# A change to a kernel

A Trainium2 kernel in raw Bass. Each change is traced through the code before it is run; then its result is given, and at the end why.

## The inputs

From the reference program:

~~~python
kernel_name = 'mk_flamingo_gated_d4_seqx_r4_f0add8'
~~~

The reference program's inputs, by name, type and shape:

~~~text
x: float32 [8, 256, 256]
ctx_768: float32 [8, 77, 192]
mask_BxS_bf1: bool [8, 256]
mask_BxS2_bf1: bool [8, 77]
g_xattn: float32 [4]
g_ffn: float32 [4]
L0_xattn_Wq: float32 [256, 128]
L0_xattn_Wk: float32 [192, 128]
L0_xattn_Wv: float32 [192, 256]
L0_xattn_W_film_in: float32 [256, 512]
L0_xattn_b_film_in: float32 [512]
L0_xattn_W_film_out: float32 [256, 512]
L0_xattn_b_film_out: float32 [512]
L0_xattn_g_norm_in: float32 [256]
L0_xattn_b_norm_in: float32 [256]
L0_xattn_g_norm_out: float32 [256]
L0_xattn_b_norm_out: float32 [256]
L0_xattn_g_ffn: float32 [256]
L0_xattn_b_ffn: float32 [256]
L0_xattn_W1: float32 [256, 1024]
L0_xattn_b1: float32 [1024]
L0_xattn_W2: float32 [1024, 256]
L0_xattn_b2: float32 [256]
L0_xattn_log_dt: float32 [256]
L0_xattn_A_re: float32 [256, 64]
L0_xattn_A_im: float32 [256, 64]
L0_xattn_C_re: float32 [256, 64]
L0_xattn_C_im: float32 [256, 64]
L0_xattn_D_skip: float32 [256]
L0_xattn_mod_gate: float32 []
L0_ffn_w_router: float32 [256, 8]
L0_ffn_w1: float32 [8, 256, 1024]
L0_ffn_b1: float32 [8, 1024]
L0_ffn_w2: float32 [8, 1024, 256]
L0_ffn_b2: float32 [8, 256]
L1_xattn_w_q: float32 [256, 1024]
L1_xattn_w_k: float32 [192, 1024]
L1_xattn_w_v: float32 [192, 1024]
L1_xattn_w_out: float32 [1024, 256]
L1_xattn_b_out: float32 [256]
L1_ffn_W1: float32 [8, 256, 1024]
L1_ffn_b1: float32 [8, 1024]
L1_ffn_W2: float32 [8, 1024, 256]
L1_ffn_b2: float32 [8, 256]
L1_ffn_Wr: float32 [256, 8]
L1_ffn_br: float32 [8]
L2_xattn_Wq: float32 [256, 1024]
L2_xattn_Wk: float32 [192, 1024]
L2_xattn_Wv: float32 [192, 1024]
L2_xattn_Wout: float32 [1024, 256]
L2_xattn_bout: float32 [256]
L2_ffn_router_w: float32 [8, 256]
L2_ffn_gate_w: float32 [8, 704, 256]
L2_ffn_up_w: float32 [8, 704, 256]
L2_ffn_down_w: float32 [8, 256, 704]
L3_xattn_Wq: float32 [256, 512]
L3_xattn_Wk: float32 [192, 512]
L3_xattn_Wv: float32 [192, 512]
L3_xattn_Wo: float32 [512, 256]
L3_xattn_bo: float32 [256]
L3_ffn_Wg: float32 [16, 256]
L3_ffn_We_gate: float32 [16, 128, 256]
L3_ffn_We_up: float32 [16, 128, 256]
L3_ffn_We_down: float32 [16, 256, 128]
L3_ffn_Ws_gate: float32 [512, 256]
L3_ffn_Ws_up: float32 [512, 256]
L3_ffn_Ws_down: float32 [256, 512]
L3_ffn_Wsg: float32 [1, 256]
~~~

## The kernel

This version passes the check below. Parts that the changes do not touch are left out, as marked.

~~~python
import math
from contextlib import ExitStack
import concourse.bass as bass
from concourse import mybir
F32 = mybir.dt.float32
F16 = mybir.dt.float16
U32 = mybir.dt.uint32
U8 = mybir.dt.uint8
ALU = mybir.AluOpType
ACT = mybir.ActivationFunctionType
X = mybir.AxisListType.X
P = 128
B, S, D = 8, 256, 256
NT = B * S // P
KD = D // P
G, DV = 77, 192
KC, CP = 2, DV // 2
GA = B * G
EPS = 1e-5
WSCALE = 64.0
INV = 1.0 / WSCALE
NEG = -1.0e30
SLOT = 4096
# ... lines 24 to 26 left out
SIN_SCALE = -6.2831850
ROUND = 12582912.0
# ... lines 29 to 34 stand in the diff
R_FI, R_FO, NR_ = 6, 8, 10
NROW = NR_ * D
C_TRI, C_IOTA, C_K16, C_MASK, C_PH, C_PHR, C_REV, C_SPARE, NCST = 128, 256, 272, 288, 296, 300, 304, 432, 464
DROPPED = 0
C_TOK = C_SPARE
# ... lines 40 to 42 left out
J_X0, J_F0, J_X1, J_X2, J_X3, J_SH, J_E3 = 0, 1, 2, 4, 6, 7, 8
def build(nc, a, out):
    ctx = ExitStack()
    with ctx:
# ... lines 47 to 56 left out
        iota16 = sb("iota16", [P, P], F16)
        less = sb("less", [P, 8, 8])
        tok1 = sb("token_numbers", [P, NT])
        wsp = sb("w_split", [P, 2, 2, SLOT], F16)
# ... lines 61 to 65 left out
        ones = sb("ones16", [P, P], F16)
        tri = sb("tri16", [P, P], F16)
        rev = sb("rev16", [P, P], F16)
        cst = sb("consts", [P, NCST])
        ident, iota = cst[:, 0:P], cst[:, C_IOTA:C_IOTA + 16]
        sc = sb("scalars", [P, 17])
        tg = sb("tanh_gates", [P, 8])
        wgt = sb("expert_weights", [P, NT, 17])
# ... lines 74 to 77 left out
        xn = sb("xn", [P, 4, D])
# ... lines 79 to 86 left out
        ps = ctx.enter_context(nc.psum_tensor("ps", [P, 8, 512], F32))
# ... lines 88 to 93 stand in the diff
                self.at = at
            def f32(self, *dims):
                n = math.prod(dims)
                v = arena[:, self.at:self.at + n]
                self.at += n
                assert self.at <= ARENA, self.at
                return shaped(v, dims)
            def f16(self, *dims):
                n = math.prod(dims)
                v = arena[:, self.at:self.at + n // 2].bitcast(F16)
                self.at += n // 2
                assert self.at <= ARENA, self.at
                return shaped(v, dims)
# ... lines 107 to 117 left out
        s_sto = [sem("piece_stored_0"), sem("piece_stored_1")]
        s_wdb = sem("biases_in_dram")
        s_xnd = sem("normed_rows_stored")
        s_xac = sem("residual_rows_stored")
        s_xr = [sem(f"residual_reloaded_{c}") for c in range(4)]
        s_w = sem("weights_split")
        s_wfree = sem("weights_used")
        s_pst = sem("pool_split_step")
        s_end = [sem(f"stage_end_{e}") for e in ("pe", "act", "dve")]
        s_out = sem("out_stored")
# ... lines 128 to 133 left out
        prog = {"pe": [], "act": [], "dve": []}
# ... lines 135 to 142 left out
        def mm3(out_ap, lhs, rhs, start, stop):
            pe.matmul(out_ap, lhs(0), rhs(0), start=start, stop=False)
            pe.matmul(out_ap, lhs(0), rhs(1), start=False, stop=False)
            return pe.matmul(out_ap, lhs(1), rhs(0), start=False, stop=stop)
        def bcast(v, n):
            return v.unsqueeze(1).to_broadcast([v.shape[0], n, v.shape[1]])
# ... lines 149 to 155 left out
        class Norm:
# ... lines 157 to 161 left out
            def __init__(self, name, src, keep=None, affine=None, reloads=0, route=None):
                self.src, self.keep, self.affine, self.reloads, self.route = src, keep, affine, reloads, route
                self.rs = Norm.stat_runs
                Norm.stat_runs += 1
                self.rt = None
# ... lines 167 to 238 left out
            def act_tiles(self):
                with act.Fori(0, NT // 4) as i:
                    for k in range(4):
# ... lines 242 to 244 left out
                        act.activation(xT[:, 0, :, bass.ds(t * P, P)], ps[:, k, 0:D].rearrange("p (c n) -> p c n", c=KD),
                                       ACT.Copy).then_inc(self.hi, 1)
        def norm_stage(n, stage):
# ... lines 248 to 252 left out
            if n.route is None:
                prog["dve"].append(lambda: barrier(dve, 2, stage))
# ... lines 255 to 260 stand in the diff
        route_sems = [sem("route_" + n) for n in ("logits_ready", "exp_arg_ready", "exp_ready", "chosen_ready",
# ... lines 262 to 264 left out
        class Route:
            def __init__(self, name, layer):
                self.layer = layer
# ... lines 268 to 313 stand in the diff
                dve.tensor_scalar(self.nt, self.nt, ROUND, None, ALU.add)
# ... lines 315 to 317 left out
                dve.tensor_scalar(self.nt, self.nt, ROUND, None, ALU.subtract)
# ... lines 319 to 341 stand in the diff
                    dve.tensor_scalar(tel, iota16[0:1, 0:NTILE], 7.0, None, ALU.min)
# ... lines 343 to 345 left out
                    dve.tensor_scalar(tef, tef, den[0:1, 2:3], None, ALU.mult)
# ... lines 347 to 353 stand in the diff
                dve.drain()
                dve.scalar_tensor_tensor(self.tlo, self.thi, -float(P), self.slot, ALU.mult, ALU.add)
                dve.drain()
                for c in range(4):
# ... lines 358 to 385 stand in the diff
                for h, to in enumerate((self.oh_tok, self.oh_hi)):
                    wv = self.wh[:, h].rearrange("p t k -> p (t k)").unsqueeze(2).to_broadcast([P, 2 * NT, GATHERS])
                    dve.tensor_tensor(to, self.oh_hi, wv, ALU.mult)
                dve.drain().then_inc(self.s_wr, 1)
# ... lines 390 to 393 left out
            def logits(self, t, norm):
                E, c0 = self.E, self.col
                pe.wait_ge(norm.free, norm.rt + t + 1 + 4)
                for c in range(KD):
                    m = mm3(ps[:, 4, t * E:(t + 1) * E], lambda h: xT[:, h, c, t * P:(t + 1) * P],
# ... lines 399 to 422 stand in the diff
                    for h, weighted in enumerate((self.oh_tok, self.oh_hi)):
                        m = pe.matmul(ps[:, 5, 0:GATHERS], self.oh_lo[:, n, :], weighted[:, n, :],
# ... lines 425 to 444 stand in the diff
                dve.drain()
# ... lines 446 to 457 left out
                s, t2 = self.s[:, :, 0:ne], self.t[:, :, 0:ne]
# ... lines 459 to 465 left out
                else:
                    io = bcast(iota[:, 0:ne], NT)
                    dve.tensor_tensor(s, io, self.ixf[:, :, 0:1].to_broadcast([P, NT, ne]), ALU.is_equal)
                    dve.tensor_tensor(t2, io, self.ixf[:, :, 1:2].to_broadcast([P, NT, ne]), ALU.is_equal)
# ... lines 470 to 479 stand in the diff
                if layer == 2:
# ... lines 481 to 488 left out
                dve.drain()
# ... lines 490 to 512 stand in the diff
        Q = TOK // P
        class Ffn:
            def __init__(self, name, job, pairs, cols, act_fn, up, down, gated, bias1, b2_row,
                         weight, dst, each=False, area=0, single=False, experts=None, before=None):
# ... lines 517 to 673 left out
        class Sorted:
# ... lines 675 to 764 left out
            def added(self, eng):
                for c in range(2):
                    eng.wait_ge(self.s_st[c], 32 * (self.loads[c] + (NTILE + 1 - c) // 2))
            def sp_part(self, sp, hook):
                sp.wait_ge(s_end[2], self.norm.stage)
                sp.dma_start(xacc[0:B * S].rearrange("(t p) d -> p t d", p=P), x[:]).then_inc(s_xac, 16)
                if self.layer == 0:
                    sp.dma_start(xacc[B * S:B * S + TROWS].rearrange("(t p) d -> p t d", p=P), x[:, 0:2, :]).then_inc(s_xac, 16)
                for c in range(4):
                    sp.wait_ge(self.norm.xn, self.norm.rt + 4 * c + 4)
# ... lines 775 to 780 stand in the diff
                    k = t % 2
                    e = sp.value_load(self.route.te[0:1, t:t + 1], min_val=0, max_val=7)
                    src = wd[self.layer][bass.ds(e, 1)].rearrange("e p n -> (e p) n")
                    if t >= 2:
                        sp.wait_ge(self.s_act, self.units + self.NH * (t - 1))
                    sp.dma_start(self.wf[:, k, 0:n1], src[:, 0:n1]).then_inc(self.s_w1[k], 16)
                    if t >= 2:
                        sp.wait_ge(self.s_hfree, self.units + self.NH * (t - 1))
                    sp.dma_start(self.wf[:, k, n1:n1 + n2], src[:, n1:n1 + n2]).then_inc(self.s_w2[k], 16)
# ... lines 790 to 792 left out
        class SortedPE:
            def __init__(self, F):
                self.F, self.slot_weights = F, F.route.pe_slot_weights
# ... lines 796 to 835 left out
            def __init__(self, F):
                self.F, self.slot_weights = F, nothing
# ... lines 838 to 856 left out
            def __init__(self, F):
                self.F, self.slot_weights = F, F.route.dve_slot_weights
# ... lines 859 to 880 left out
        class SortedPool:
            def __init__(self, F, pool):
                self.F, self.pool = F, pool
# ... lines 884 to 910 left out
            def add(self, t):
                F, pool = self.F, self.pool
                k = t % 2
                pool.wait_ge(F.s_y, F.tiles + t + 1 + 2)
                if t == 0:
                    pool.wait_ge(F.route.s_row, F.layer + 1)
                    pool.wait_ge(s_xac, 16 * (F.layer + 2))
                else:
                    pool.wait_ge(F.s_st[1 - k], 32 * (F.loads[1 - k] + (t + 1) // 2))
                    pool.memset(spare[:, 62:63], 0.0).then_inc(F.s_yf, 1)
                for q in range(2):
                    n = 2 * t + q
# ... lines 923 to 928 stand in the diff
            def __init__(self, name, jobq, jobk, inner, dh, layer, merged, before=None):
# ... lines 930 to 971 left out
            def events(self, T):
# ... lines 973 to 993 left out
                if T < last and self.merged and g % 2 == 0:
                    if g > 0 and b + 1 < B:
                        ev.append(("q", b + 1, g // 2 - 1))
                    elif g == 0 and b > 0:
                        ev.append(("q", b, G_ // 2 - 1))
# ... lines 999 to 1005 stand in the diff
                G_ = self.G
# ... lines 1007 to 1135 left out
        class AttnPE:
            def __init__(self, A):
                self.A = A
            def event(self, k, b, g, i):
                A = self.A
                T, U = b * A.G + g + i * A.G, b * A.G + g
# ... lines 1142 to 1202 left out
            def __init__(self, A):
                self.A = A
# ... lines 1205 to 1238 left out
            def __init__(self, A):
                self.A = A
# ... lines 1241 to 1291 left out
            def __init__(self, A, sp):
                self.A, self.sp = A, sp
# ... lines 1294 to 1316 left out
            def pe_part():
                for j in sorted({A.jobq, A.jobk}):
                    pe.wait_ge(s_w, j + 1)
                if not A.merged:
                    pe.wait_ge(A.s_z, 1)
                A.walk(pe.Fori, AttnPE(A))
                pe.drain().then_inc(s_wfree, len({A.jobq, A.jobk}))
                barrier(pe, 0, stage)
            def act_part():
                if not A.merged:
                    act.wait_ge(A.s_z, 1)
                A.walk(act.Fori, AttnACT(A))
                barrier(act, 1, stage)
# ... lines 1330 to 1487 left out
            def pe_part(self):
                pe.wait_ge(self.s_t, 1)
                for g in range(D // 8):
                    l = self.e2[:, 8 * g:8 * g + 8, :].rearrange("p d a -> p (d a)")
                    r = self.e1[:, 8 * g:8 * g + 8, :].rearrange("p d a -> p (d a)")
                    m = pe.matmul(ps[:, g // 4, (g % 4) * P:(g % 4 + 1) * P], l, r, start=True, stop=True)
                    if g % 4 == 3:
                        m.then_inc(self.s_k, 1)
# ... lines 1496 to 1508 left out
        rows = L0.f32(NROW)
        TG, TR = 4, 4
# ... lines 1511 to 1514 left out
        def row(n, w=D):
# ... lines 1516 to 1560 left out
            def pe_part(self):
                pe.wait_ge(s_w, J_X0 + 1)
                pe.wait_ge(self.s_z, 1)
                self.walk(pe.Fori, self.pe_step)
# ... lines 1565 to 1614 left out
            def act_part(self):
                act.wait_ge(self.s_z, 1)
                self.walk(act.Fori, self.act_step)
# ... lines 1618 to 1755 left out
            def __init__(self):
                self.s_t = [sem(f"toeplitz_loaded_{r}") for r in range(TR)]
                self.s_tfree = credit("toeplitz_used", TR)
                self.s_y = sem("conv_full")
                self.s_yfree = credit("conv_bank_free", TR)
# ... lines 1761 to 1858 left out
        prog["act"].append(last0.act_stats)
# ... lines 1860 to 1866 stand in the diff
            prog["pe"].append(r.pe_part)
            if layer == 3:
                finish_stage()
            return r
        def experts(F, dense=None):
            def act_part():
                F.walk(act.Fori, SortedACT(F))
                F.added(act)
                for c in range(4):
                    act.dma_start(x[:, 4 * c:4 * c + 4, :], xacc[4 * c * P:4 * (c + 1) * P].rearrange("(t p) d -> p t d", p=P))\
                        .then_inc(s_xr[c], 16)
# ... lines 1878 to 1891 left out
        def ffn(f):
            prog["dve"].append(f.dve_part)
            prog["act"].append(f.act_part)
            prog["pe"].append(f.pe_part)
        by_expert = lambda t, e, j: wgt[:, bass.ds(t, 1), bass.ds(e, 1)].rearrange("p a b -> p (a b)")
        e0 = Sorted("moe0", [P] * 8, ACT.Relu, False, route(0))
# ... lines 1898 to 1902 left out
        e1 = Sorted("moe1", [P] * 8, ACT.Gelu, False, route(1))
# ... lines 1904 to 1909 left out
        e2 = Sorted("moe2", cols2, ACT.Silu, True, route(2), before=e0)
        experts(e2)
        finish_stage()
# ... lines 1913 to 1928 stand in the diff
                self.src, self.rows, self.n, self.job, self.at = src, rows_, n, job, at
                self.first, self.last, self.dram = first, last, dram
                self.number = len(pieces)
                self.staged = sum(p.dram is not None for p in pieces)
                self.last_of_group = False
                pieces.append(self)
        pieces = []
        def job_pieces(job, parts):
            r = []
            for n, (src, rows_, at) in enumerate(parts):
                w = src.shape[1]
                r.append(Piece(src, rows_, w, job=job, at=at, first=n == 0, last=n == len(parts) - 1).number)
            return r
# ... lines 1942 to 1958 left out
        STREAM = job_pieces(J_X0, [(a["wx0"][:, 0:1280], P, 0), (a["wx0"][:, 1280:2304], P, 1280), (a["wx0c"], CP, 2304)])
# ... lines 1960 to 1965 left out
        BESIDE = {}
        BESIDE[a1] = expert_pieces("we1", 1, full_cuts)
# ... lines 1968 to 1970 left out
        BESIDE[a2] = expert_pieces("we2", 2, [(0, 1408), (1408, 2816), (2816, 4096)])
        STREAM += [a2, e2]
# ... lines 1973 to 1984 stand in the diff
                if n >= 2:
                    sp.wait_ge(s_pc, n - 1)
                sp.dma_start(raw[0:p.rows, n % 2, 0:p.n], p.src).then_inc(s_raw[n % 2], 16)
            def store(n):
                if n < 0 or pieces[n].dram is None:
                    return
                p = pieces[n]
                sp.wait_ge(s_pc, n + 1)
                sp.dma_start(p.dram.rearrange("p (h n) -> p h n", h=2), stg[:, p.staged % 2, :, 0:p.n].bitcast(F32))\
                    .then_inc(s_sto[p.staged % 2], 16)
# ... lines 1995 to 2049 left out
        def _(sp):
# ... lines 2051 to 2067 left out
            def biases():
# ... lines 2069 to 2072 left out
                cols = [wd[l][:, :, (N1[l] + 4096) // 2:(N1[l] + 4352) // 2] for l in range(2)]
                for l in range(2):
                    b1v = b1c[:, 8 + 64 * l:72 + 64 * l].rearrange("p (e n) -> p e n", e=8)
                    sp.dma_start(wd[l][:, :, 2048:2056].rearrange("e p n -> p e n"), b1v).then_inc(s_wdb, 16)
                    sp.dma_start(cols[l].rearrange("e p n -> p e n"), zeros.rearrange("p (e n) -> p e n", e=8)).then_inc(s_wdb, 16)
                sp.wait_ge(s_wdb, 64)
                for l in range(2):
                    for h in range(2):
                        sp.dma_start(cols[l][:, 32 * h, :], b2s[1 + 8 * l:9 + 8 * l, h].bitcast(F32)).then_inc(s_wdb, 16)
            load, store = sp_piece(sp)
# ... lines 2083 to 2102 stand in the diff
                    load(step_)
                    store(step_ - 1)
                    if pieces[step_].last_of_group:
# ... lines 2106 to 2113 stand in the diff
            pool.memset(dsk[:], 0.0).then_inc(s_zero, 1)
# ... lines 2115 to 2140 left out
            def film_rows():
# ... lines 2142 to 2151 left out
                step(pool.tensor_tensor(frow[32:33], frr[32:33, 2 * D:6 * D], frow[32:33], ALU.subtract))
# ... lines 2153 to 2159 stand in the diff
                    for n in BESIDE[step_]:
# ... lines 2161 to 2166 left out
        def _(_pe):
# ... lines 2168 to 2171 left out
        def _(_act):
# ... lines 2173 to 2176 left out
        def _(_dve):
# ... lines 2178 to 2185 left out
    def kp(w, rows=P):
# ... lines 2187 to 2189 left out
        return c(np.concatenate(parts, axis=-1))
    cst = np.zeros((P, NCST), np.float32)
# ... lines 2192 to 2243 left out
~~~

## The check

Each version is built for the chip and then run in the instruction-level simulator with its race detector on. The run must end, and the outputs must be finite and agree with the reference within bounds. A version can fail by a data race, a semaphore race, a deadlock, NaN or inf, wrong values, a read of memory that it has not written, or a refusal by the build. The simulator fills memory that was never written with NaN and refuses most reads of bytes that still belong to an earlier tile. The race detector takes semaphore waits and drains, with what follows from them, as order. Queue order serves between TensorE's matmuls and transposes, except in the row-tile case below; on another engine it does not order a compute instruction's write after an earlier compute instruction's read, whatever the distance. It also counts as data races, when nothing orders them, two engines on one PSUM bank and 32-partition quadrant, reads included; two matmuls from different row tiles of one tiling mode into one bank and quadrant; and two Pool instructions in which different Q7 cores both read or both write the same 16 partitions, the cores being counted from each operand's start partition. A wait on an engine's compute instruction covers its earlier compute instructions. Most reads of SBUF or PSUM bytes last written under another tensor's name are refused, padding included.

## Change 1, to the kernel above

~~~diff
--- before.py
+++ after.py
@@ -29,6 +29,7 @@
 CAPACITY = int(1.5 * B * S * 2 / 8)
 TROWS, NTILE = 256, 23
 GATHERS = NTILE * TROWS // P
+STEPS3 = 24
 N1, N2 = (4112, 4112, 5632), (4352, 4352, 3072)
 KROW = 384
 R_GIN, R_BIN, R_GF, R_BF, R_GOUT, R_BOUT = range(6)
@@ -88,6 +89,8 @@
         kdram = nc.dram_tensor("s4_kernel", [D, KROW, 2], F16, kind="Internal").ap()
         xnd = nc.dram_tensor("normed_rows", [B * S, D], F32, kind="Internal").ap()
         xacc = nc.dram_tensor("residual_rows", [B * S + TROWS, D], F32, kind="Internal").ap()
+        wd3 = nc.dram_tensor("split_experts_3", [16, P, 768], F32, kind="Internal").ap()
+        y2d = nc.dram_tensor("expert_rows_3", [2 * B * S + P, D], F32, kind="Internal").ap()
         wd = [nc.dram_tensor(f"split_experts_{l}", [8, P, (N1[l] + N2[l]) // 2], F32, kind="Internal").ap() for l in range(3)]
         class Area:
             def __init__(self, at=0):
@@ -255,6 +258,7 @@
                 prog["act"].append(lambda: barrier(act, 1, stage))
                 prog["pe"].append(lambda: barrier(pe, 0, stage))
         ROUTE_END = 3072
+        ROUTE3_END = 4608
         WORK = ROUTE_END
         WSLOT = WORK + 5120
         ONEHOT = WSLOT + 8704
@@ -268,46 +272,48 @@
                 self.col, self.E = ROUTERS[layer]
                 self.full, self.arg, self.ex, self.sel, self.pos, self.s_te, self.s_oh, self.s_tk, self.s_ls, self.s_ix, \
                     self.s_wr, self.s_wl, self.s_row = route_sems
-                E = self.E
+                ne = self.ne = 16 if layer == 3 else 8
+                self.rows_, self.nt_, self.cols_ = (P, 2 * STEPS3, 2 * STEPS3) if layer == 3 else (TROWS, NTILE, GATHERS)
+                ntile, cols = self.nt_, self.cols_
                 ar = Area()
                 self.L = ar.f32(NT, 17)
                 self.mx = ar.f32(NT, 8)
                 self.ix = ar.f32(NT, 8)
                 self.ixf = ar.f32(NT, 2)
-                self.io = ar.f32(16)
                 self.e = ar.f32(NT, 17)
                 self.s = ar.f32(NT, 16)
                 self.t = ar.f32(NT, 16)
                 self.h = ar.f16(NT, 16)
                 self.den = ar.f32(NT)
-                if layer < 3:
-                    self.oh = ar.f32(NT, 2, 8)
-                    self.pr = ar.f32(NT, 2, 8)
-                    self.pos2 = ar.f32(NT, 8)
-                    self.slot = ar.f32(NT, 2)
-                    self.thi = ar.f32(NT, 2)
-                    self.tlo = ar.f32(NT, 2)
-                    self.w2 = ar.f32(NT, 2)
-                    self.wh = ar.f16(2, NT, 2)
-                    self.row = ar.f32(GATHERS)
-                    self.pad = ar.f32(NTILE, 2)
-                    self.to = ar.f32(GATHERS).bitcast(U32)
-                    self.wsl = ar.f32(GATHERS)
-                    self.nt, self.base, self.cum = (ar.f32(8) for _ in range(3))
-                    self.c88 = ar.f32(8, 8)
-                    self.cmp = ar.f32(NTILE, 8)
-                    self.tef, self.tel = ar.f32(NTILE + 1), ar.f32(NTILE + 1)
-                    self.te = ar.f32(NTILE + 1).bitcast(U32)
-                    self.ids = ar.f32(GATHERS).bitcast(U32)
-                    assert ar.at <= ROUTE_END
-                    onehot = Area(ONEHOT)
-                    self.oh_lo = onehot.f16(2 * NT, P)
-                    self.oh_hi = onehot.f16(2 * NT, GATHERS)
-                    self.oh_tok = onehot.f16(2 * NT, GATHERS)
+                self.oh = ar.f32(NT, 2, ne)
+                self.pr = ar.f32(NT, 2, ne)
+                self.pos2 = ar.f32(NT, ne)
+                self.slot = ar.f32(NT, 2)
+                self.thi = ar.f32(NT, 2)
+                self.tlo = ar.f32(NT, 2)
+                self.w2 = ar.f32(NT, 2)
+                self.wh = ar.f16(2, NT, 2) if layer < 3 else None
+                self.row = ar.f32(cols)
+                self.pad = ar.f32(cols)
+                self.to = ar.f32(cols).bitcast(U32)
+                self.wsl = ar.f32(cols) if layer < 3 else None
+                self.nt, self.base, self.cum = (ar.f32(ne) for _ in range(3))
+                self.c88 = ar.f32(ne, ne)
+                self.cmp = ar.f32(ntile, ne)
+                self.tef, self.tel = ar.f32(ntile + 1), ar.f32(ntile + 1)
+                self.te = ar.f32(ntile + 1).bitcast(U32)
+                self.ids = ar.f32(cols).bitcast(U32)
+                self.less = less[:] if layer < 3 else ar.f32(16, 16)
+                assert ar.at <= (ROUTE3_END if layer == 3 else ROUTE_END), ar.at
+                onehot = Area(ONEHOT)
+                self.oh_lo = onehot.f16(2 * NT, P)
+                self.oh_hi = onehot.f16(2 * NT, cols)
+                self.oh_tok = onehot.f16(2 * NT, cols)
+                self.end = onehot.at
             def tiles(self):
-                layer, den = self.layer, self.den
-                total = ps[:, 5, NT * 8:NT * 8 + 8]
-                dve.tensor_scalar(self.nt, total, 1.0 / TROWS, (TROWS - 1.0) / TROWS - 0.5 + 0.5 / TROWS, ALU.mult, ALU.add)
+                layer, den, ne, rows_, ntile, cols = self.layer, self.den, self.ne, self.rows_, self.nt_, self.cols_
+                total = ps[:, 5, NT * ne:NT * ne + ne]
+                dve.tensor_scalar(self.nt, total, 1.0 / rows_, (rows_ - 1.0) / rows_ - 0.5 + 0.5 / rows_, ALU.mult, ALU.add)
                 if layer == 1:
                     dve.tensor_reduce(den[:, 1:2], total, X, ALU.add)
                 dve.drain()
@@ -319,23 +325,23 @@
                 if layer == 1:
                     dve.tensor_copy(fits[:, 1:2], den[0:1, 2:3])
                 dve.drain()
-                dve.tensor_tensor(self.c88, bcast(self.nt, 8), less[:], ALU.mult)
+                dve.tensor_tensor(self.c88, bcast(self.nt, ne), self.less, ALU.mult)
                 dve.drain()
                 dve.tensor_reduce(self.base, self.c88, X, ALU.add)
                 dve.drain()
-                pos = ps[:, 5, 0:NT * 8].rearrange("p (t e) -> p t e", t=NT)
+                pos = ps[:, 5, 0:NT * ne].rearrange("p (t e) -> p t e", t=NT)
                 dve.tensor_tensor(self.cum, self.base, self.nt, ALU.add)
-                dve.scalar_tensor_tensor(self.pos2, bcast(self.base, NT), float(TROWS), pos, ALU.mult, ALU.add)
-                dve.drain()
-                nth = iota16[0:1, 0:NTILE].unsqueeze(2).to_broadcast([1, NTILE, 8])
-                dve.tensor_tensor(self.cmp[0:1], bcast(self.cum[0:1], NTILE), nth, ALU.is_le)
-                dve.tensor_tensor(self.pr, self.oh, self.pos2.unsqueeze(2).to_broadcast([P, NT, 2, 8]), ALU.mult)
-                dve.drain()
-                tef, tel = self.tef[0:1, 0:NTILE], self.tel[0:1, 0:NTILE]
+                dve.scalar_tensor_tensor(self.pos2, bcast(self.base, NT), float(rows_), pos, ALU.mult, ALU.add)
+                dve.drain()
+                nth = iota16[0:1, 0:ntile].unsqueeze(2).to_broadcast([1, ntile, ne])
+                dve.tensor_tensor(self.cmp[0:1], bcast(self.cum[0:1], ntile), nth, ALU.is_le)
+                dve.tensor_tensor(self.pr, self.oh, self.pos2.unsqueeze(2).to_broadcast([P, NT, 2, ne]), ALU.mult)
+                dve.drain()
+                tef, tel = self.tef[0:1, 0:ntile], self.tel[0:1, 0:ntile]
                 dve.tensor_reduce(tef, self.cmp[0:1], X, ALU.add)
                 dve.tensor_reduce(self.slot, self.pr, X, ALU.add)
                 dve.drain()
-                dve.tensor_scalar(tef, tef, 7.0, None, ALU.min)
+                dve.tensor_scalar(tef, tef, ne - 1.0, None, ALU.min)
                 dve.tensor_scalar(self.thi, self.slot, 1.0 / P, 0.5 / P - 0.5, ALU.mult, ALU.add)
                 dve.drain()
                 if layer == 1:
@@ -347,7 +353,7 @@
                     dve.drain()
                     dve.tensor_tensor(tef, tef, tel, ALU.add)
                     dve.drain()
-                dve.tensor_copy(self.te[0:1, 0:NTILE], tef)
+                dve.tensor_copy(self.te[0:1, 0:ntile], tef)
                 dve.tensor_scalar(self.thi, self.thi, ROUND, None, ALU.add)
                 dve.drain().then_inc(self.s_te, 1)
                 dve.tensor_scalar(self.thi, self.thi, ROUND, None, ALU.subtract)
@@ -358,28 +364,38 @@
                     n = slice(8 * c, 8 * c + 8)
                     hi, lo = (v[:, 4 * c:4 * c + 4, :].rearrange("p t k -> p (t k)").unsqueeze(2)
                               for v in (self.thi, self.tlo))
-                    dve.tensor_tensor(self.oh_hi[:, n, :], bcast(iota16[:, 0:GATHERS], 8),
-                                      hi.to_broadcast([P, 8, GATHERS]), ALU.is_equal)
+                    dve.tensor_tensor(self.oh_hi[:, n, :], bcast(iota16[:, 0:cols], 8),
+                                      hi.to_broadcast([P, 8, cols]), ALU.is_equal)
                     dve.tensor_tensor(self.oh_lo[:, n, :], bcast(iota16[:], 8), lo.to_broadcast([P, 8, P]), ALU.is_equal)
                     dve.drain().then_inc(self.s_oh, 1)
             def lists(self):
-                ids, w = ps[:, 6, 0:GATHERS], wgt[:, :, 0:8].unsqueeze(2).to_broadcast([P, NT, 2, 8])
+                ne, cols = self.ne, self.cols_
+                ids, w = ps[:, 6, 0:cols], wgt[:, :, 0:ne].unsqueeze(2).to_broadcast([P, NT, 2, ne])
                 dve.tensor_tensor(self.oh, self.oh, w, ALU.mult)
                 dve.drain()
                 dve.tensor_reduce(self.w2, self.oh, X, ALU.add)
                 dve.drain()
                 dve.wait_ge(self.s_ls, self.layer + 1)
                 dve.tensor_scalar(self.row, ids, 1.0, 0.0, ALU.subtract, ALU.max)
-                dve.tensor_scalar(self.pad.rearrange("p t q -> p (t q)"), ids, 0.0, None, ALU.is_equal)
+                dve.tensor_scalar(self.pad, ids, 0.0, None, ALU.is_equal)
                 dve.drain()
                 dve.tensor_copy(self.ids, self.row)
                 dve.drain().then_inc(self.s_ix, 1)
+                spare_rows = cst[:, C_TOK + NT:C_TOK + NT + 2]
+                if self.layer == 3:
+                    dve.tensor_scalar(self.tef[:, 0:1], spare_rows[:, 0:1], float(B * S), None, ALU.add)
+                    dve.drain()
+                    dve.scalar_tensor_tensor(self.row, self.pad, self.tef[:, 0:1], self.row, ALU.mult, ALU.add)
+                    dve.drain()
+                    dve.scalar_tensor_tensor(self.to, ps[:, 6, 64:64 + cols], float(B * S), self.row, ALU.mult, ALU.add)
+                    dve.drain().then_inc(self.s_wr, 1)
+                    return
                 dve.tensor_scalar(self.w2, self.w2, 1024.0, None, ALU.mult)
-                spare_rows = cst[:, C_TOK + NT:C_TOK + NT + 2]
-                dve.tensor_tensor(self.pad, self.pad, bcast(spare_rows, NTILE), ALU.mult)
+                pad = self.pad.rearrange("p (t q) -> p t q", q=2)
+                dve.tensor_tensor(pad, pad, bcast(spare_rows, NTILE), ALU.mult)
                 dve.drain()
                 dve.tensor_copy(self.wh[:, 0], self.w2)
-                dve.tensor_tensor(self.to, self.row, self.pad.rearrange("p t q -> p (t q)"), ALU.add)
+                dve.tensor_tensor(self.to, self.row, self.pad, ALU.add)
                 dve.drain()
                 dve.tensor_tensor(self.wh[:, 1], self.w2, self.wh[:, 0], ALU.subtract)
                 dve.drain()
@@ -399,24 +415,28 @@
                             lambda h: rws[:, h, c0 + c * E:c0 + (c + 1) * E], c == 0, c == KD - 1)
                 m.then_inc(self.full, 1)
             def pe_part(self):
-                if self.layer < 3:
-                    pe.wait_ge(self.sel, self.layer + 1)
-                    pe.matmul(ps[:, 5, 0:NT * 8], tri[:], self.h[:, :, 0:8], start=True, stop=True)
-                    for t in range(NT - 1):
-                        rest = NT - 1 - t
-                        src = self.h[:, t:t + 1, 0:8].to_broadcast([P, rest, 8])
-                        m = pe.matmul(ps[:, 5, (t + 1) * 8:NT * 8], ones[:], src, start=False,
-                                      stop=True, skip_group_check=True)
-                    for t in range(NT):
-                        m = pe.matmul(ps[:, 5, NT * 8:NT * 8 + 8], ones[:], self.h[:, t, 0:8], start=t == 0,
-                                      stop=t == NT - 1)
-                    m.then_inc(self.pos, 1)
-                    for n in range(2 * NT):
-                        if n % 8 == 0:
-                            pe.wait_ge(self.s_tk, 4 * self.layer + n // 8 + 1)
-                        m = pe.matmul(ps[:, 6, 0:GATHERS], self.oh_lo[:, n, :], self.oh_tok[:, n, :], start=n == 0,
+                ne, cols = self.ne, self.cols_
+                pe.wait_ge(self.sel, self.layer + 1)
+                pe.matmul(ps[:, 5, 0:NT * ne], tri[:], self.h[:, :, 0:ne], start=True, stop=True)
+                for t in range(NT - 1):
+                    rest = NT - 1 - t
+                    src = self.h[:, t:t + 1, 0:ne].to_broadcast([P, rest, ne])
+                    m = pe.matmul(ps[:, 5, (t + 1) * ne:NT * ne], ones[:], src, start=False,
+                                  stop=True, skip_group_check=True)
+                for t in range(NT):
+                    m = pe.matmul(ps[:, 5, NT * ne:NT * ne + ne], ones[:], self.h[:, t, 0:ne], start=t == 0,
+                                  stop=t == NT - 1)
+                m.then_inc(self.pos, 1)
+                for n in range(2 * NT):
+                    if n % 8 == 0:
+                        pe.wait_ge(self.s_tk, 4 * self.layer + n // 8 + 1)
+                    m = pe.matmul(ps[:, 6, 0:cols], self.oh_lo[:, n, :], self.oh_tok[:, n, :], start=n == 0,
+                                  stop=n == 2 * NT - 1)
+                if self.layer == 3:
+                    for n in range(1, 2 * NT, 2):
+                        m = pe.matmul(ps[:, 6, 64:64 + cols], self.oh_lo[:, n, :], self.oh_hi[:, n, :], start=n == 1,
                                       stop=n == 2 * NT - 1)
-                    m.then_inc(self.s_ls, 1)
+                m.then_inc(self.s_ls, 1)
             def pe_slot_weights(self):
                 pe.wait_ge(self.s_wr, self.layer + 1)
                 for n in range(2 * NT):
@@ -425,20 +445,18 @@
                                       start=n == 0 and h == 0, stop=n == 2 * NT - 1 and h == 1)
                 m.then_inc(self.s_wl, 1)
             def act_part(self):
-                ne = 16 if self.layer == 3 else 8
                 act.wait_ge(self.arg, self.layer + 1)
                 act.activation(self.e[:, :, 0:self.E], self.e[:, :, 0:self.E], ACT.Exp).then_inc(self.ex, 1)
-                if self.layer < 3:
-                    for t in range(NT):
-                        if t % 4 == 0:
-                            act.wait_ge(self.s_oh, 4 * self.layer + t // 4 + 1)
-                        m = act.activation(self.oh_tok[:, 2 * t:2 * t + 2, :], self.oh_hi[:, 2 * t:2 * t + 2, :], ACT.Copy,
-                                           scale=tok1[:, t:t + 1])
-                        if t % 4 == 3:
-                            m.then_inc(self.s_tk, 1)
+                for t in range(NT):
+                    if t % 4 == 0:
+                        act.wait_ge(self.s_oh, 4 * self.layer + t // 4 + 1)
+                    m = act.activation(self.oh_tok[:, 2 * t:2 * t + 2, :], self.oh_hi[:, 2 * t:2 * t + 2, :], ACT.Copy,
+                                       scale=tok1[:, t:t + 1])
+                    if t % 4 == 3:
+                        m.then_inc(self.s_tk, 1)
             def dve_part(self):
                 E, layer = self.E, self.layer
-                ne = 16 if layer == 3 else 8
+                ne = self.ne
                 L, e = self.L, self.e
                 dve.wait_ge(self.full, NT * (layer + 1))
                 dve.tensor_scalar(L[:, :, 0:E], ps[:, 4, 0:NT * E].rearrange("p (t e) -> p t e", t=NT), INV, None, ALU.mult)
@@ -470,10 +488,11 @@
                     dve.drain()
                     dve.tensor_tensor(s, s, t2, ALU.add)
                 dve.drain()
-                if layer < 3:
-                    dve.tensor_copy(self.h[:, :, 0:8], s).then_inc(self.sel, 1)
-                    dve.tensor_tensor(self.oh, iota[:, 0:8].unsqueeze(1).unsqueeze(1).to_broadcast([P, NT, 2, 8]),
-                                      self.ixf[:].unsqueeze(3).to_broadcast([P, NT, 2, 8]), ALU.is_equal)
+                dve.tensor_copy(self.h[:, :, 0:ne], s).then_inc(self.sel, 1)
+                dve.tensor_tensor(self.oh, iota[:, 0:ne].unsqueeze(1).unsqueeze(1).to_broadcast([P, NT, 2, ne]),
+                                  self.ixf[:].unsqueeze(3).to_broadcast([P, NT, 2, ne]), ALU.is_equal)
+                if layer == 3:
+                    dve.tensor_tensor(self.less, bcast(iota, 16), iota.unsqueeze(2).to_broadcast([P, 16, 16]), ALU.is_lt)
                 dve.drain()
                 dve.wait_ge(self.ex, layer + 1)
                 den = self.den[:]
@@ -490,23 +509,21 @@
                 dve.tensor_scalar(den, den, tg[:, 4 + layer:5 + layer], INV, ALU.mult, ALU.mult)
                 dve.drain()
                 dve.tensor_tensor(wgt[:, :, 0:ne], s, den.unsqueeze(2).to_broadcast([P, NT, ne]), ALU.mult)
-                if layer < 3:
-                    dve.drain()
-                    dve.wait_ge(self.pos, layer + 1)
-                if layer == 0:
-                    dve.tensor_scalar(t2, ps[:, 5, 0:NT * 8].rearrange("p (t e) -> p t e", t=NT), float(CAPACITY), None, ALU.is_lt)
-                    dve.drain()
-                    dve.tensor_tensor(wgt[:, :, 0:8], wgt[:, :, 0:8], t2, ALU.mult)
-                    dve.drain()
-                if layer < 3:
-                    self.tiles()
-                    self.lists()
                 if layer == 3:
                     dve.tensor_scalar(e[:, :, 16:17], e[:, :, 16:17], 1.0, None, ALU.add)
                     dve.drain()
                     dve.reciprocal(e[:, :, 16:17], e[:, :, 16:17])
                     dve.drain()
                     dve.tensor_scalar(wgt[:, :, 16:17], e[:, :, 16:17], tg[:, 7:8], INV, ALU.mult, ALU.mult)
+                dve.drain()
+                dve.wait_ge(self.pos, layer + 1)
+                if layer == 0:
+                    dve.tensor_scalar(t2, ps[:, 5, 0:NT * 8].rearrange("p (t e) -> p t e", t=NT), float(CAPACITY), None, ALU.is_lt)
+                    dve.drain()
+                    dve.tensor_tensor(wgt[:, :, 0:8], wgt[:, :, 0:8], t2, ALU.mult)
+                    dve.drain()
+                self.tiles()
+                self.lists()
                 dve.drain()
         TOK = 512
         NCH = B * S // TOK
@@ -775,6 +792,7 @@
                     sp.dma_start(xnd[4 * c * P:4 * (c + 1) * P].rearrange("(t p) d -> p t d", p=P),
                                  self.norm.keep[:, 4 * c:4 * c + 4, :]).then_inc(s_xnd, 16)
                 sp.wait_ge(s_wdb, 128)
+                stored(sp, self)
                 sp.wait_ge(self.route.s_te, self.layer + 1)
                 n1, n2 = self.n1 // 2, self.n2 // 2
                 for t in range(NTILE):
@@ -923,6 +941,170 @@
                     pool.indirect_dma_start(xacc, bass.IndirectOffsetOnAxis(ap=F.route.to[:, n:n + 1], axis=0),
                                             F.ysb[:, k, q * D:(q + 1) * D], None, compute_op=ALU.add)\
                         .then_inc(F.s_st[k], 16)
+        def stored(sp, step_):
+            n = len([p for p in pieces if p.dram is not None and p.number <= STORES[step_]])
+            for c in range(2):
+                sp.wait_ge(s_sto[c], 16 * ((n + 1 - c) // 2))
+        class Sparse:
+            def __init__(self, route, prev):
+                self.route, self.norm = route, route.norm
+                at = Area(ROUTE3_END)
+                self.xin = at.f32(2 * STEPS3, D)
+                assert at.at <= ONEHOT
+                self.yv = Area(ROUTE3_END).f32(2, NT, D)
+                ar = Area(ONEHOT)
+                self.xe = ar.f16(2, 2, 2 * 2 * P)
+                self.hh = ar.f16(2, 2, 2 * P)
+                self.hf = ar.f32(2, 2 * P)
+                self.ysb = ar.f32(2, 2, D)
+                self.w = wsp[:].rearrange("p a h n -> p (a h n)")[:, 0:8 * 1536].rearrange("p (s h n) -> p s h n", s=8, h=2)
+                self.s_tf, self.s_th, self.s_tl, self.s_up, self.s_act = prev.s_tf, prev.s_th, prev.s_tl, prev.s_up, prev.s_act
+                self.s_upfree, self.s_hhi, self.s_h, self.s_hfree, self.s_y = \
+                    prev.s_upfree, prev.s_hhi, prev.s_h, prev.s_hfree, prev.s_y
+                self.s_in, self.s_st = prev.s_in, prev.s_st
+                self.s_w = [prev.s_w1[0], prev.s_w2[0], prev.s_w1[1], prev.s_w2[1]]
+                self.rounds = [prev.loads[c] + (NTILE + 1 - c) // 2 for c in range(2)]
+                self.T0, self.U0, self.F0 = prev.tiles + NTILE, prev.units + NTILE * prev.NH, NTILE * prev.NH
+            def sp_part(self, sp):
+                for c in range(4):
+                    sp.wait_ge(self.norm.xn, self.norm.rt + 4 * c + 4)
+                    sp.dma_start(xnd[4 * c * P:4 * (c + 1) * P].rearrange("(t p) d -> p t d", p=P),
+                                 self.norm.keep[:, 4 * c:4 * c + 4, :]).then_inc(s_xnd, 16)
+                stored(sp, self)
+                sp.wait_ge(s_wfree, J_X3 + 1)
+                sp.wait_ge(self.route.s_te, 4)
+                for t in range(2 * STEPS3):
+                    e = sp.value_load(self.route.te[0:1, t:t + 1], min_val=0, max_val=15)
+                    if t == 5:
+                        sp.wait_ge(s_wfree, J_SH + 1)
+                    if t >= 8:
+                        sp.wait_ge(self.s_hfree, self.U0 + t // 2 - 3)
+                    sp.dma_start(self.w[:, t % 8].rearrange("p h n -> p (h n)").bitcast(F32),
+                                 wd3[bass.ds(e, 1)].rearrange("e p n -> (e p) n")).then_inc(self.s_w[t // 2 % 4], 16)
+                for c in range(4):
+                    for j in range(2):
+                        if c == 0:
+                            sp.wait_ge(self.s_st[j], 32 * (self.rounds[j] + STEPS3 // 2))
+                    for j in range(2):
+                        rows_ = y2d[j * B * S + 4 * c * P:j * B * S + 4 * (c + 1) * P]
+                        sp.dma_start(self.yv[:, j, 4 * c:4 * c + 4, :], rows_.rearrange("(t p) d -> p t d", p=P))\
+                            .then_inc(s_xr[c], 16)
+                for c in range(4):
+                    sp.wait_ge(self.s_h, self.U0 + 4 + STEPS3 + c + 1)
+                    sp.dma_start(out[:, 4 * c:4 * c + 4, :], x[:, 4 * c:4 * c + 4, :]).then_inc(s_out, 16)
+            def pool_part(self, pool):
+                pool.wait_ge(self.route.s_ix, 4)
+                pool.wait_ge(s_xnd, 64 * 4)
+                for t in range(2 * STEPS3):
+                    pool.indirect_dma_start(self.xin[:, t, :], None, xnd,
+                                            bass.IndirectOffsetOnAxis(ap=self.route.ids[:, t:t + 1], axis=0))\
+                        .then_inc(self.s_in[t % 2], 16)
+                pool.wait_ge(self.route.s_wr, 4)
+                for s_ in range(STEPS3):
+                    pool.wait_ge(self.s_y, self.T0 + 2 + s_ + 1)
+                    for k in range(2):
+                        n = 2 * s_ + k
+                        pool.indirect_dma_start(y2d, bass.IndirectOffsetOnAxis(ap=self.route.to[:, n:n + 1], axis=0),
+                                                self.ysb[:, s_ % 2, k, :], None, compute_op=ALU.add)\
+                            .then_inc(self.s_st[s_ % 2], 16)
+            def pe_part(self):
+                for c in range(2):
+                    pe.wait_ge(self.s_in[c], 32 * self.rounds[c] + 16 * STEPS3)
+                self.pe_turn(0)
+                self.pe_turn(1)
+                self.pe_up(0)
+                for s_ in range(STEPS3):
+                    if s_ + 2 < STEPS3:
+                        self.pe_turn(s_ + 2)
+                    if s_ + 1 < STEPS3:
+                        self.pe_up(s_ + 1)
+                    self.pe_down(s_)
+            def pe_turn(self, s_):
+                pe.wait_ge(self.s_tl, self.T0 + s_ + 1)
+                for d in range(KD):
+                    for k in range(2):
+                        m = pe.transpose(ps[:, 6 + s_ % 2, (2 * d + k) * P:(2 * d + k + 1) * P],
+                                         self.xin[:, 2 * s_ + k, d * P:(d + 1) * P], ident)
+                m.then_inc(self.s_tf, 1)
+            def pe_up(self, s_):
+                r = s_ % 2
+                pe.wait_ge(self.s_w[s_ % 4], self.loaded(s_))
+                pe.wait_ge(self.s_tl, self.T0 + 2 + s_ + 1)
+                pe.wait_ge(self.s_h, self.U0 + 4 + s_ - 1)
+                for k in range(2):
+                    for g in range(2):
+                        o = ps[:, r, (2 * g + k) * P:(2 * g + k + 1) * P]
+                        for d in range(KD):
+                            at = g * D + d * P
+                            m = mm3(o, lambda h: self.w[:, (2 * s_ + k) % 8, h, at:at + P],
+                                    lambda h: self.xe[:, r, h, (2 * d + k) * P:(2 * d + k + 1) * P], d == 0, d == KD - 1)
+                m.then_inc(self.s_up, 1)
+            def loaded(self, s_):
+                return 16 * self.rounds[s_ % 4 // 2] + 32 * (s_ // 4 + 1)
+            def pe_down(self, s_):
+                r = s_ % 2
+                pe.wait_ge(self.s_h, self.U0 + 4 + s_ + 1)
+                pe.wait_ge(self.s_y, self.T0 + 2 + s_ - 1)
+                for k in range(2):
+                    m = mm3(ps[:, 4 + r, k * D:(k + 1) * D], lambda h: self.hh[:, r, h, k * P:(k + 1) * P],
+                            lambda h: self.w[:, (2 * s_ + k) % 8, h, 2 * D:3 * D], True, True)
+                m.then_inc(self.s_hfree, 1)
+            def act_part(self):
+                self.act_turn(0)
+                self.act_turn(1)
+                self.act_up(0)
+                for s_ in range(STEPS3):
+                    if s_ + 2 < STEPS3:
+                        self.act_turn(s_ + 2)
+                    if s_ + 1 < STEPS3:
+                        self.act_up(s_ + 1)
+                    self.act_y(s_)
+            def act_turn(self, s_):
+                act.wait_ge(self.s_tf, self.T0 + s_ + 1)
+                if s_ >= 2:
+                    act.wait_ge(self.s_up, self.U0 + s_ - 1)
+                act.activation(self.xe[:, s_ % 2, 0, :], ps[:, 6 + s_ % 2, :], ACT.Copy).then_inc(self.s_th, 1)
+            def act_up(self, s_):
+                r = s_ % 2
+                act.wait_ge(self.s_up, self.U0 + s_ + 1)
+                act.wait_ge(self.s_upfree, self.F0 + s_ - 1)
+                act.activation(self.hf[:, r, :], ps[:, r, 0:2 * P], ACT.Silu, scale=INV).then_inc(self.s_act, 1)
+                act.wait_ge(self.s_upfree, self.F0 + s_ + 1)
+                act.wait_ge(self.s_hfree, self.U0 + s_ - 1)
+                act.activation(self.hh[:, r, 0, :], ps[:, r, 2 * P:4 * P], ACT.Copy).then_inc(self.s_hhi, 1)
+            def act_y(self, s_):
+                r = s_ % 2
+                act.wait_ge(self.s_hfree, self.U0 + s_ + 1)
+                act.wait_ge(self.s_st[r], 32 * (self.rounds[r] + s_ // 2))
+                act.activation(self.ysb[:, r].rearrange("p k d -> p (k d)"), ps[:, 4 + r, :], ACT.Copy).then_inc(self.s_y, 1)
+            def dve_part(self):
+                self.dve_turn(0)
+                self.dve_turn(1)
+                self.dve_up(0)
+                for s_ in range(STEPS3):
+                    if s_ + 2 < STEPS3:
+                        self.dve_turn(s_ + 2)
+                    if s_ + 1 < STEPS3:
+                        self.dve_up(s_ + 1)
+                for c in range(4):
+                    dve.wait_ge(s_xr[c], 16 * 5)
+                    for t in range(4 * c, 4 * c + 4):
+                        for j in range(2):
+                            m = dve.scalar_tensor_tensor(x[:, t, :], self.yv[:, j, t, :], self.route.w2[:, t, j:j + 1],
+                                                         x[:, t, :], ALU.mult, ALU.add)
+                            dve.drain()
+                    m.then_inc(self.s_h, 1)
+            def dve_turn(self, s_):
+                r = s_ % 2
+                dve.wait_ge(self.s_th, self.T0 + s_ + 1)
+                dve.tensor_tensor(self.xe[:, r, 1, :], ps[:, 6 + r, :], self.xe[:, r, 0, :], ALU.subtract).then_inc(self.s_tl, 1)
+            def dve_up(self, s_):
+                r = s_ % 2
+                hf = ps[:, r, 2 * P:4 * P]
+                dve.wait_ge(self.s_act, self.U0 + s_ + 1)
+                dve.scalar_tensor_tensor(hf, hf, INV, self.hf[:, r, :], ALU.mult, ALU.mult).then_inc(self.s_upfree, 1)
+                dve.wait_ge(self.s_hhi, self.U0 + s_ + 1)
+                dve.tensor_tensor(self.hh[:, r, 1, :], hf, self.hh[:, r, 0, :], ALU.subtract).then_inc(self.s_h, 1)
         def fits_of(eng, layer):
             return eng.value_load(fits[0:1, layer:layer + 1], min_val=0, max_val=1)
         class Attn:
@@ -999,7 +1181,7 @@
                 return ev
             def uses_first(self, T):
                 ev = self.events(T)
-                if self.merged or any(e[0] == "out" for e in ev):
+                if self.merged or self.G == 2 or any(e[0] == "out" for e in ev):
                     return ev
                 return [e for e in ev if e[0] in ("pv", "v", "q", "k")] + [e for e in ev if e[0] not in ("pv", "v", "q", "k")]
             def plan(self):
@@ -1860,7 +2042,7 @@
         finish_stage()
         def route(layer):
             r = Route(f"route{layer}", layer)
-            r.norm = Norm(f"n{layer}e", x, keep=Area(ROUTE_END).f32(NT, D), route=r)
+            r.norm = Norm(f"n{layer}e", x, keep=Area(ROUTE3_END if layer == 3 else ROUTE_END).f32(NT, D), route=r)
             norm(r.norm)
             prog["dve"].append(r.dve_part)
             prog["act"].append(r.act_part)
@@ -1913,16 +2095,16 @@
         norm(n3 := Norm("n3", x, keep=Area(ROUTE_END).f32(NT, D), reloads=3))
         attn_stage(a3 := Attn("a3", J_X3, J_X3, 512, 64, 3, False, a2), stage[0])
         stage[0] += 1
-        route(3)
+        r3 = route(3)
         up3s = lambda w, g, k, j: w[:, g * 1024 + k * 512 + j * P:g * 1024 + k * 512 + (j + 1) * P]
         down3s = lambda w, j: w[:, 2048 + j * D:2048 + (j + 1) * D]
         shared = lambda t, e, j: wgt[:, bass.ds(t, 1), 16:17].rearrange("p a b -> p (a b)")
-        ffn(f3 := Ffn("shared3", J_SH, 0, [P] * 4, ACT.Silu, up3s, down3s, True, None, None, shared, x, single=True))
+        ffn(Ffn("shared3", J_SH, 0, [P] * 4, ACT.Silu, up3s, down3s, True, None, None, shared, x, single=True, area=r3.end))
         finish_stage()
-        up3 = lambda w, g, k, j: w[:, 768 * j + g * D + k * P:768 * j + g * D + (k + 1) * P]
-        down3 = lambda w, j: w[:, 768 * j + 512:768 * (j + 1)]
-        by_pack = lambda t, e, j: wgt[:, bass.ds(t, 1), bass.ds(4 * e + j, 1)].rearrange("p a b -> p (a b)")
-        ffn(Ffn("moe3", J_E3, 2, [P] * 4, ACT.Silu, up3, down3, True, None, None, by_pack, x, each=True, before=f3))
+        e3 = Sparse(r3, e2)
+        prog["dve"].append(e3.dve_part)
+        prog["act"].append(e3.act_part)
+        prog["pe"].append(e3.pe_part)
         finish_stage()
         class Piece:
             def __init__(self, src, rows_, n, job=None, at=0, first=False, last=False, dram=None):
@@ -1973,12 +2155,9 @@
         HOOKS[e2] = job_pieces(J_X3, [(a["wx3"], P, 0), (a["wx3c"], CP, 2048)]) + job_pieces(J_SH, halves("ws3"))
         for F, ps_ in HOOKS.items():
             HOOKS[F] = {3 + 3 * n: p for n, p in enumerate(ps_)}
-        late = []
-        for e in range(4):
-            v = a["we3"][e]
-            late += job_pieces(J_E3 + e, [(v[:, 0:1536], P, 0), (v[:, 1536:3072], P, 1536)])
-        BESIDE[a3] = late[0:2]
-        STREAM += [a3] + late[2:]
+        BESIDE[a3] = [Piece(a["we3"][e // 4][:, 768 * (e % 4):768 * (e % 4 + 1)], P, 768, dram=wd3[e]).number for e in range(16)]
+        STREAM += [a3, e3]
+        STORES = {e0: STREAM[STREAM.index(e0) - 1], e1: BESIDE[a1][-1], e2: BESIDE[a2][-1], e3: BESIDE[a3][-1]}
         def sp_piece(sp):
             def load(n):
                 p = pieces[n]
@@ -2083,20 +2262,23 @@
             for step_ in STREAM:
                 if step_ == "film rows":
                     continue
-                if isinstance(step_, Sorted):
+                if step_ is e3:
+                    e3.sp_part(sp)
+                elif isinstance(step_, Sorted):
                     step_.sp_part(sp, lambda t: t in HOOKS[step_] and load(HOOKS[step_][t]))
                 elif isinstance(step_, Attn):
                     beside = BESIDE[step_]
                     def between(T):
-                        j = T // 2 + 2
-                        if j < len(beside) and T % 2 == 0:
+                        per = 1 if step_ is a3 else 2
+                        j = T // per + 2
+                        if j < len(beside) and T % per == 0:
                             load(beside[j])
-                        if T % 2 == 1 and j - 2 < len(beside):
+                        if T % per == per - 1 and j - 2 < len(beside):
                             store(beside[j - 2])
                     for j in range(2):
                         load(beside[j])
                     AttnSP(step_, sp).run(between)
-                    assert len(beside) <= step_.G * B // 2 or step_ is a3
+                    assert len(beside) <= step_.G * B // (1 if step_ is a3 else 2)
                 else:
                     if step_ == pieces_before_experts:
                         biases()
@@ -2106,8 +2288,7 @@
                         store(step_)
             for s in s_end:
                 sp.wait_ge(s, stage[0])
-            sp.dma_start(out, x[:]).then_inc(s_out, 16)
-            sp.wait_ge(s_out, 16)
+            sp.wait_ge(s_out, 64)
         @block.gpsimd
         def _(pool):
             start_carrier(pool)
@@ -2153,7 +2334,9 @@
                 film_steps.append(n_step[0])
             split = pool_piece(pool)
             for step_ in STREAM:
-                if step_ == "film rows":
+                if step_ is e3:
+                    e3.pool_part(pool)
+                elif step_ == "film rows":
                     pool.wait_ge(s_end[2], 1)
                     film_rows()
                 elif isinstance(step_, Attn):
~~~

### Trace

1. The diff in order.
   - Constants and DRAM: STEPS3 = 24, `wd3` [16,P,768], `y2d` [4224,256].
   - Route: generalised to ne = 16, 128-row tiles and 48 columns. For layer 3 `less` lies in the arena, `pad` becomes flat, and `ROUTE3_END` = 4608.
   - `lists`, `pe_part`, `act_part`, `dve_part`: layer 3 now takes the sorting path through PSUM banks 5 and 6. It also computes choice number and destination row.
   - `Sorted.sp_part`: gains `stored(sp, self)`.
   - New class `Sparse`: banks 0-1, 4-5 and 6-7, with the semaphores of `prev` continued.
   - `uses_first`: a `G == 2` case.
   - Stages: `shared3` moves to `area=r3.end`, and `moe3` is replaced by `e3`.
   - Streaming: 16 pieces beside a3, and a `STORES` table.
   - Tail: the output is stored inside `e3.sp_part`, with `s_out` at 64. Pool calls `e3.pool_part`.

2. Does bank 5 hold the counts? NT*ne = 256 plus 16 gives 272 fp32, under 512. The totals use `start=t == 0`, which clears bits only and leaves the positions' data in place; the positions are finished by then. In bank 6 the ids take columns 0..47 and the choice sum columns 64..111. Its `start=n == 1` comes after the ids group has ended. Nothing is lost there.

3. Are 48 tiles enough? There are 2048*2 = 4096 choices, or 32 tiles' worth, and each of 16 experts adds less than one tile, so the count stays within 48. The tail tiles are all padding and are clamped to expert 15.

4. Arena sizes. `xin` has 48*256 = 12288 words from 4608, ending at 16896. ONEHOT = 3072+5120+8704 = 16896, so the assertion holds with equality. The one-hots take 2048+768+768 = 3584. The `Sparse` work takes 1024+512+512+1024 = 3072 from the same base, below `r3.end` = 20480. `keep` ends at 8704 under `xin`; Pool waits `s_xnd` >= 256 before the first gather, so those rows have been stored.

5. Weight slots. Eight slots of 1536 halves make 12288 of 16384. Slot 5 spans 7680..9216 and first crosses 8192; `t == 5` waits `s_wfree` for J_SH. At t = 8 the wait is U0+1, so step 0 is done with slots 0 and 1. At t = 47 it is U0+20, and step 19 used slots 38%8 = 6 and 7. Reuse is closed.

6. Loads against `loaded(s_)`. Step 0 waits 16*rounds+32 on `s_w[0]`, raised by t = 0 and 1. Step 4 waits for +64, raised by t = 8 and 9. The t = 8 load needs `s_hfree` from step 0, so it cannot fill step 0's count early.

7. The PSUM hand-off for step s.
   - PE turn s needs `s_tl` T0+s+1; with two initial credits that is s-1 completed splits, so the bank's turn s-2 is done.
   - ACT takes hi, then DVE takes lo after `s_th`.
   - In the up bank, ACT reads and raises `s_act`. DVE scales and raises `s_upfree`; ACT waits F0+s+1, copies and raises `s_hhi`; DVE subtracts. The two engines alternate.
   - The next up in that bank waits `s_h` U0+4+s-1, which is step s-2's increment with the four credits.
   - Down bank 4+r waits `s_y` T0+2+s-1, the copy of step s-2. No collision appears.

8. Final loads. `s_st[j]` at 32*(rounds+12) matches 12 steps per parity with two scatters each. `s_xr[c]` had 48 and gains 32, giving 80 = 16*5. `s_out` gets four increments of 16, so 64 is reached. No wait goes unmet.

9. Who writes `y2d` before its first read? The name is new, so every line that can touch it is in the diff. There are three: the declaration with `kind="Internal"`, the scatter in `pool_part`, and the load into `yv`. The scatter reads `pool.indirect_dma_start(y2d, ..., self.ysb[:, s_ % 2, k, :], None, compute_op=ALU.add)`. The Trainium skill's DMA page says an accumulate reads its destination and writes it later, so step 0, k = 0 already reads `y2d` rows.

10. Could that read be defined by something earlier? In the old path `xacc` is filled by `sp.dma_start(xacc[0:B * S]...)`, its spare rows by a second `sp.dma_start` at layer 0, and Pool waits `s_xac` first. `y2d` has no such store, no zero fill and no wait. The sum for a real row is therefore NaN + y = NaN. Each real row is hit once by destination choice*2048 + token, so nothing later replaces it.

11. Propagation. SP loads rows 0..4095 into `yv`. DVE forms `x = yv * w2 + x` over every token, and x goes to `out`. The product with NaN is NaN whatever the weight.

12. Padding rows. If `spare_rows[:, 0:1]` holds 2048+p (its contents are left out), `tef` is 4096+p. k = 0 and k = 1 of one step, and neighbouring steps, can then both accumulate into row 4096+p with no wait between. The old path used two spare columns and waited on `s_st[1 - k]`. Tail tiles are all padding, so a race finding is possible too, if two such scatters are compared by row. It comes after the first accumulate onto unwritten memory.

13. Weighing. The unwritten accumulate target is certain and earliest; the simulator's fill turns it into NaN. The padding overlap is the second candidate, as a data race. A refusal to read unwritten DRAM would be the same fault under another name. The forecast is NaN on the way to the output.

Verdict before the run: it produces NaN or inf (chance of passing: 6 in 100).

### Result

The version failed with a data race.

~~~text
RaceCondition: Single-core race (core 0)
READ(expert_rows_3) without proper synchronization with prior op WRITE(expert_rows_3) that updates moe0_rows_added_0 to 800, but this READ only waited on moe0_rows_added_0 >= 768. Both are SDMA packets (numbered per (queue, engine) ring, over the whole run, in the order their producers registered them): prior is packet #325 on SWDGE queue 0 (qPoolDynamic) engine 15; current is packet #327 on SWDGE queue 0 (qPoolDynamic) engine 15: same ring (engine 15), but no packet from #325 up to (not including) #327 carries DMB, and a bit on the later packet itself orders nothing before it. Remedy: DMB on  [cut]
Prior Instruction I-5626 :  PL DMACopy out=[dt.float32@expert_rows_3_set:[[256, 4224], [1, 256]]] in=[dt.float32@arena_set+19200:[[23400, 128], [1, 256]], dt.uint32@arena_set+2993:[[23400, 128], [1, 1]], R[Pool_last_index_5624]] queue=qPoolDynamic mode=Copy oob_is_err=True cce_op=AluOpType.add single_packet=False ant_dge_precooked=False  update:S[moe0_rows_added_0]+=16
Current Instruction I-5633 :  PL DMACopy out=[dt.float32@expert_rows_3_set:[[256, 4224], [1, 256]]] in=[dt.float32@arena_set+19712:[[23400, 128], [1, 256]], dt.uint32@arena_set+2995:[[23400, 128], [1, 1]], R[Pool_last_index_5631]] queue=qPoolDynamic mode=Copy oob_is_err=True cce_op=AluOpType.add single_packet=False ant_dge_precooked=False  update:S[moe0_rows_added_1]+=16
~~~

## Trying a fix

Step 12 found it: `to` columns 2993 and 2995 are scatters n=1 and n=3, both likely padding row 4096+p. The prior reaches 800; the current awaited 768. Steps 9 and 10 add the unwritten read. Plain stores need one padding row per slot.

~~~diff
--- before.py
+++ after.py
@@ -91,5 +91,5 @@
         xacc = nc.dram_tensor("residual_rows", [B * S + TROWS, D], F32, kind="Internal").ap()
         wd3 = nc.dram_tensor("split_experts_3", [16, P, 768], F32, kind="Internal").ap()
-        y2d = nc.dram_tensor("expert_rows_3", [2 * B * S + P, D], F32, kind="Internal").ap()
+        y2d = nc.dram_tensor("expert_rows_3", [2 * B * S + 2 * STEPS3 * P, D], F32, kind="Internal").ap()
         wd = [nc.dram_tensor(f"split_experts_{l}", [8, P, (N1[l] + N2[l]) // 2], F32, kind="Internal").ap() for l in range(3)]
         class Area:
@@ -387,4 +387,8 @@
                     dve.drain()
                     dve.scalar_tensor_tensor(self.row, self.pad, self.tef[:, 0:1], self.row, ALU.mult, ALU.add)
+                    dve.drain()
+                    dve.scalar_tensor_tensor(self.pad, self.pad, float(P), iota16[:, 0:cols], ALU.mult, ALU.mult)
+                    dve.drain()
+                    dve.tensor_tensor(self.row, self.row, self.pad, ALU.add)
                     dve.drain()
                     dve.scalar_tensor_tensor(self.to, ps[:, 6, 64:64 + cols], float(B * S), self.row, ALU.mult, ALU.add)
@@ -1006,5 +1010,5 @@
                         n = 2 * s_ + k
                         pool.indirect_dma_start(y2d, bass.IndirectOffsetOnAxis(ap=self.route.to[:, n:n + 1], axis=0),
-                                                self.ysb[:, s_ % 2, k, :], None, compute_op=ALU.add)\
+                                                self.ysb[:, s_ % 2, k, :], None)\
                             .then_inc(self.s_st[s_ % 2], 16)
             def pe_part(self):
~~~

Padding of column n goes to 4096 + 128n + p, at most 10239 of 10240 rows and exact in fp32. Real rows are unique, so no two scatters meet, and plain stores read no unwritten row. Added drains order the in-place `pad` update. Risks are the left-out value of `spare_rows` and a later fault in `Sparse` that the race hid, such as a credit count or a weight scale; both look modest. Chance of passing: 80 in 100.

The patched version passed the check.

The run confirms that nothing is left to report with distinct padding rows and plain stores; neither hunk was tested alone, and the version was not run on a chip. The patch cures the fault and the unwritten read together, and adds no wait between scatters. It gives up the accumulate, which unique real rows never needed, and `y2d` grows from 4224 to 10240 rows. The use of `spare_rows` rested on a left-out line. The numbers 2993 and 2995 in the message are arena offsets; they are columns 1 and 3 of `to`, as the try takes them.

## Why change 1 failed

Scatters of neighbouring steps both accumulate into a padding row, with no wait between them. In one ring a read or a write after an earlier write is not ordered, and nothing is ordered across engines. The old path's `add` waited on `s_st[1 - k]`; `act_y` in `Sparse` waits only for step s-2.

On a chip the Trainium skill's DMA page says such additions can be lost, here likely in rows from 4096 up, which `yv` never loads. Accumulating onto unwritten `y2d` would be real harm (not run).

The trace in hindsight. Step 12 reached the cause but called it only "possible" and placed it "after the first accumulate onto unwritten memory"; step 13 then ranked NaN first. It was assumed, without checking, that the NaN would stop the run before the second step's scatter. The scatter merely stores NaN in DRAM; the path of step 11 meets an engine only after all 24 steps.

The race was also countable. There are 6144 slots for 4096 choices, so 2048 padding slots fall on 128 partitions, and a partial tile always pads its last partitions. Neighbouring steps had no wait between them, as `pool_part` and `32 * (self.rounds[r] + s_ // 2)` show.

Steps 9 and 10 stand as code facts, though no run shows them. The patched version lacks that fault: its scatters read no destination, and each of rows 0 to 4095 is stored once before `yv` loads it. The sums in steps 4 to 8 recount correctly.

To carry over. When scatters, adding or plain, send padding to spare rows, check that each one waits for every earlier one that may hit the same row, or that each has rows of its own, even if nobody reads them. Rank such a race by its place in the run against a NaN that shows only later.
